# A change to a kernel

A Trainium2 kernel in Tile for eight cores. Each change is traced through the code before it is run; then its result is given, and at the end why.

## The inputs

From the reference program:

~~~python
kernel_name = 'mk_sandwich_d1_jaxref_r4_2397e0'
~~~

The reference program's inputs, by name, type and shape, before any split over the cores:

~~~text
L0_attn_h_t: bfloat16 [4, 2048, 512]
L0_attn_Wc: bfloat16 [512, 128]
L0_attn_bc: bfloat16 [128]
L0_attn_Wcq: bfloat16 [128, 512]
L0_attn_bcq: bfloat16 [512]
L0_attn_Wqr: bfloat16 [128, 256]
L0_attn_bqr: bfloat16 [256]
L0_attn_Wckv: bfloat16 [512, 128]
L0_attn_bckv: bfloat16 [128]
L0_attn_Wck: bfloat16 [128, 512]
L0_attn_bck: bfloat16 [512]
L0_attn_Wkr: bfloat16 [512, 256]
L0_attn_bkr: bfloat16 [256]
L0_attn_Wv: bfloat16 [128, 512]
L0_attn_bv: bfloat16 [512]
L0_attn_Wo: bfloat16 [512, 512]
L0_attn_bo: bfloat16 [512]
L0_ffn_gate_w: bfloat16 [64, 512]
L0_ffn_gate_up_proj: bfloat16 [64, 512, 384]
L0_ffn_down_proj: bfloat16 [64, 192, 512]
L0_ffn_shared_gate_w: bfloat16 [384, 512]
L0_ffn_shared_up_w: bfloat16 [384, 512]
L0_ffn_shared_down_w: bfloat16 [512, 384]
~~~

## The kernel

This version passes the check below.

~~~python
import numpy as np
import ml_dtypes
import concourse.bass as bass
import concourse.tile as tile
from concourse import mybir
from concourse.libnrt import get_dma_mask_from_physical, logical_to_physical_core_id, PhysicalAddress
BF = mybir.dt.bfloat16
F32 = mybir.dt.float32
I32 = mybir.dt.int32
ALU = mybir.AluOpType
ACTF = mybir.ActivationFunctionType
AX = mybir.AxisListType
GROUPS = [list(range(8))]
BIG = 1e15
SCALER = 1.0 / float(np.sqrt(48.0))
P = 128
NT = 8
EPS = 1e-5
def input_shard_spec():
    c8 = ("core_a", "core_b", "hbm")
    return {
        "L0_ffn_gate_up_proj": (c8, None, None),
        "L0_ffn_down_proj": (c8, None, None),
    }
def _consts():
    bf = ml_dtypes.bfloat16
    c = {}
    c["ident"] = np.eye(128)
    ind = np.zeros((128, 16, 4))
    for X in range(2):
        for r in range(4):
            ind[64 * X + 48 + r, :, r] = 1
    c["ind"] = ind.reshape(128, 64)
    sel = np.zeros((128, 16, 64))
    for h in range(16):
        for d in range(16):
            sel[(h % 6) * 16 + d, h, 32 + d] = 1
        for r in range(4):
            for r2 in range(4):
                if r2 != r:
                    sel[97 + r, h, 48 + r2] = -BIG
    c["sel"] = sel.reshape(128, 1024)
    ax = np.zeros((128, 1024))
    ax[96] = 1
    for r in range(4):
        ax[97 + r] = (np.arange(1024) % 4) == r
    c["ax"] = ax
    e0 = np.zeros((128, 128))
    e0[0] = 1
    c["e0"] = e0
    c["slt"] = np.triu(np.ones((128, 128)), 1)
    c["iota"] = np.tile(np.arange(128.0), (128, 1))
    seg = np.ones((128, 8, 64))
    seg[:, :, 0] = 0
    c["seg"] = seg.reshape(128, 512)
    c["pcol"] = np.arange(128.0).reshape(128, 1)
    names, off, parts = {}, 0, []
    for k, v in c.items():
        names[k] = (off, v.shape[1])
        off += v.shape[1]
        parts.append(v)
    return np.concatenate(parts, 1).astype(bf), names
def kernel(tc, ins, outs):
    nc = tc.nc
    out = outs[0][:, :, :]
    g = {k.replace("L0_attn_", "").replace("L0_ffn_", ""): v[tuple(slice(None) for _ in v.shape)] for k, v in ins.items()}
    x_in = g["h_t"].flatten_outer_dims().rearrange("(p T) f -> p T f", T=64)
    cdata, cn = _consts()
    cdram = nc.inline_tensor(cdata, name="cpack")
    sdata = np.stack([np.arange(128.0), np.arange(128.0) + 1, np.full(128, -0.5), np.full(128, EPS)], 1).astype(np.float32)
    sdram = nc.inline_tensor(sdata, name="cscol")
    v_dram = nc.dram_tensor("v_dram", [1024, 512], BF)
    o_dram = nc.dram_tensor("o_dram", [1024, 512], BF)
    xag = nc.dram_tensor("xag", [8, NT, P, 512], BF)
    part = nc.dram_tensor("part", [64 * P, 512], BF)
    part_rows = part[:, :]
    part4 = part[0:8192, :].rearrange("(r w p) f -> r w p f", r=8, p=P)
    from contextlib import ExitStack
    with ExitStack() as st:
        cp = st.enter_context(tc.tile_pool(name="const", bufs=1))
        wp = st.enter_context(tc.tile_pool(name="w", bufs=1))
        bp = st.enter_context(tc.tile_pool(name="big", bufs=1))
        sp = st.enter_context(tc.tile_pool(name="sm", bufs=4))
        tp = st.enter_context(tc.tile_pool(name="tmp", bufs=3))
        ep = st.enter_context(tc.tile_pool(name="exp", bufs=2))
        pst = st.enter_context(tc.tile_pool(name="pst", bufs=1, space=bass.MemoryType.PSUM))
        psm = st.enter_context(tc.tile_pool(name="psm", bufs=2, space=bass.MemoryType.PSUM))
        psb = st.enter_context(tc.tile_pool(name="psb", bufs=2, space=bass.MemoryType.PSUM))
        psg = st.enter_context(tc.tile_pool(name="psg", bufs=1, space=bass.MemoryType.PSUM))
        pid = nc.sync.partition_id()
        bufA = bp.tile([P, 2, NT, 512], BF, name="bufA", tag="A")
        x_sb = bufA[:, 0, :, :]
        xnT = bufA[:, 1, :, :].rearrange("p (k a) f -> p k (a f)", k=4)
        for w in range(0, NT, 2):
            nc.sync.dma_start(out=x_sb[:, w:w + 2, :], in_=x_in[:, bass.ds(pid * 8 + w, 2), :])
        call = cp.tile([P, cdata.shape[1]], BF, name="call")
        nc.scalar.dma_start(out=call[:, 0:128], in_=cdram[:, 0:128])
        scol = cp.tile([P, 4], F32, name="scol")
        nc.scalar.dma_start(out=scol[:], in_=sdram[:, :])
        C = {k: call[:, o:o + n] for k, (o, n) in cn.items()}
        ident = C["ident"]
        def load(name, shape, src, eng=nc.sync):
            t = wp.tile(shape, BF, name=name)
            eng.dma_start(out=t[:], in_=src)
            return t
        Wc = load("Wc", [P, 4, 128], g["Wc"].rearrange("(k p) n -> p k n", p=P), nc.scalar)
        Wckv = load("Wckv", [P, 4, 128], g["Wckv"].rearrange("(k p) n -> p k n", p=P), nc.scalar)
        Wkr = wp.tile([P, 4, 288], BF, name="Wkr")
        nc.gpsimd.memset(Wkr[:, :, 256:288], 0.0)
        nc.scalar.dma_start(out=Wkr[:, :, 0:256], in_=g["Wkr"].rearrange("(k p) n -> p k n", p=P))
        nc.scalar.dma_start(out=call[:, 128:], in_=cdram[:, 128:])
        nc.scalar.preload_act_table_set("natural_log_exp_and_others")
        Wv = load("Wv", [P, 512], g["Wv"][:, :])
        bvb = wp.tile([P, 512], BF, name="bvb")
        nc.gpsimd.memset(bvb[:], 0.0)
        nc.sync.dma_start(out=bvb[0:1, :], in_=g["bv"].rearrange("(o n) -> o n", o=1))
        WQ = wp.tile([P, 16, 64], BF, name="WQ")
        WK = wp.tile([P, 16, 64], BF, name="WK")
        nc.gpsimd.memset(WQ[:, :, 48:64], 0.0)
        nc.gpsimd.memset(WK[:, :, 32:64], 0.0)
        nc.sync.dma_start(out=WQ[:, :, 0:32], in_=g["Wcq"].rearrange("p (h d) -> p h d", h=16))
        nc.sync.dma_start(out=WQ[:, :, 32:48], in_=g["Wqr"].rearrange("p (h d) -> p h d", h=16))
        nc.sync.dma_start(out=WK[:, :, 0:32], in_=g["Wck"].rearrange("p (h d) -> p h d", h=16))
        SelA = C["sel"].rearrange("p (h d) -> p h d", h=16)
        nc.sync.dma_start(out=SelA[96:97, :, 0:32], in_=g["bck"].rearrange("(o h d) -> o h d", o=1, h=16))
        nc.sync.dma_start(out=SelA[96:97, :, 32:48], in_=g["bkr"].rearrange("(o h d) -> o h d", o=1, h=16))
        qb = wp.tile([P, 16], BF, name="qb")
        nc.gpsimd.memset(qb[:], 0.0)
        bcol = wp.tile([P, 2], BF, name="bcol")
        with nc.allow_non_contiguous_dma(reason="bias columns"):
            nc.sync.dma_start(out=bcol[:, 0:1], in_=g["bc"].rearrange("(p o) -> p o", o=1))
            nc.sync.dma_start(out=bcol[:, 1:2], in_=g["bckv"].rearrange("(p o) -> p o", o=1))
            for X in range(2):
                nc.sync.dma_start(out=qb[64 * X:64 * X + 32, :], in_=g["bcq"].rearrange("(h d) -> d h", h=16))
                nc.sync.dma_start(out=qb[64 * X + 32:64 * X + 48, :], in_=g["bqr"].rearrange("(h d) -> d h", h=16))
        Wo = load("Wo", [P, 4, 512], g["Wo"].rearrange("(k p) n -> p k n", p=P))
        bos = wp.tile([1, 512], BF, name="bos")
        nc.sync.dma_start(out=bos[:], in_=g["bo"].rearrange("(o n) -> o n", o=1))
        gw = load("gw", [64, 512], g["gate_w"][:, :])
        sgu = bp.tile([P, 6, 512], BF, name="sgu")
        nc.sync.dma_start(out=sgu[:, 0:3, :], in_=g["shared_gate_w"].rearrange("(c p) n -> p c n", p=P))
        nc.sync.dma_start(out=sgu[:, 3:6, :], in_=g["shared_up_w"].rearrange("(c p) n -> p c n", p=P))
        sdw = bp.tile([P, 4, 384], BF, name="sdw")
        nc.sync.dma_start(out=sdw[:], in_=g["shared_down_w"].rearrange("(c p) n -> p c n", p=P))
        zt = bp.tile([P, 512], BF, name="zt")
        nc.gpsimd.memset(zt[:], 0.0)
        def transpose4(dst, src, n=4, rows=P, eng=None):
            pt = pst.tile([P, 4, 128], BF, name="pt")
            for j in range(n):
                nc.tensor.transpose(pt[:, j, 0:rows], src[0:rows, j * 128:(j + 1) * 128], ident[0:rows, 0:rows])
            (eng or nc.vector.tensor_copy)(dst, pt[:, 0:n, 0:rows])
        def act_copy(o, i):
            nc.scalar.activation(o, i, ACTF.Copy)
        def rstd_of(src, mv, rs):
            st6 = sp.tile([P, 6], F32, name="st6")
            nc.vector.bn_stats(st6[:], src)
            nc.vector.bn_aggr(mv, st6[:])
            ve = sp.tile([P, 1], F32, name="ve")
            nc.vector.tensor_scalar(ve[:], mv[:, 1:2], EPS, None, ALU.add)
            nc.gpsimd.tensor_tensor(rs, ve[:], scol[:, 2:3], ALU.pow)
        def act_rstd(rs, var, scale):
            nc.scalar.activation(rs, var, ACTF.Ln, bias=scol[:, 3:4], scale=scale)
            nc.scalar.activation(rs, rs, ACTF.Exp, scale=-0.5)
        mvs = [None] * NT
        rss = [None] * NT
        for w in range(NT + 1):
            if w < NT:
                mvs[w] = sp.tile([P, 2], F32, name="mv")
                rss[w] = sp.tile([P, 1], F32, name="rs")
                st6 = sp.tile([P, 6], F32, name="st6")
                nc.vector.bn_stats(st6[:], x_sb[:, w, :])
                nc.vector.bn_aggr(mvs[w][:], st6[:])
                act_rstd(rss[w][:], mvs[w][:, 1:2], 1.0)
            if w:
                v = w - 1
                xn = tp.tile([P, 512], BF, name="xn", tag="xn")
                nc.vector.tensor_scalar(xn[:], x_sb[:, v, :], mvs[v][:, 0:1], rss[v][:], ALU.subtract, ALU.mult)
                transpose4(xnT[:, :, v * P:(v + 1) * P], xn[:], eng=act_copy if v % 2 else None)
        bcf = wp.tile([P, 2], F32, name="bcf")
        nc.vector.tensor_copy(bcf[:], bcol[:])
        QB = wp.tile([P, 16, 4], BF, name="QB")
        nc.vector.tensor_tensor(QB[:], C["ind"].rearrange("p (h r) -> p h r", h=16), qb[:].unsqueeze(2).to_broadcast([P, 16, 4]), ALU.add)
        cqT = bp.tile([P, 1024], BF, name="cqT")
        ckvT = bp.tile([P, 1024], BF, name="ckvT")
        krT = bp.tile([P, 3, 1024], BF, name="krT")
        nc.gpsimd.tensor_copy(krT[96:128, :, :], C["ax"][96:128, :].unsqueeze(1).to_broadcast([32, 3, 1024]))
        def latent(hh, which):
            sl = slice(hh * 512, hh * 512 + 512)
            pm = psm.tile([P, 512], F32, name="pm")
            if which < 2:
                W, M, c0 = (Wckv, Wc)[which], 128, 0
            else:
                W, M, c0 = Wkr, 96, 96 * (which - 2)
            for k in range(4):
                nc.tensor.matmul(pm[0:M, :], W[:, k, c0:c0 + M], xnT[:, k, sl], start=(k == 0), stop=(k == 3))
            if which == 0:
                nc.scalar.activation(ckvT[:, sl], pm[:], ACTF.Identity, bias=bcf[:, 1:2])
            elif which == 1:
                nc.scalar.activation(cqT[:, sl], pm[:], ACTF.Identity, bias=bcf[:, 0:1])
            else:
                nc.vector.tensor_copy(krT[0:96, which - 2, sl], pm[0:96, :])
        V2 = bp.tile([P, 128, 33], BF, name="V2", tag="s5")
        nc.gpsimd.memset(V2[:, :, 32:33], 1.0)
        vsrc = v_dram[:, :].rearrange("(g t) (j d) -> (t j) g d", t=8, j=16)
        for hh in range(2):
            latent(hh, 0)
            for w in range(4 * hh, 4 * hh + 4):
                pm = psm.tile([P, 512], F32, name="pm")
                nc.tensor.matmul(pm[:], ckvT[:, w * P:(w + 1) * P], Wv[:], start=True, stop=False)
                nc.tensor.matmul(pm[:], C["e0"], bvb[:], start=False, stop=True)
                vt = tp.tile([P, 512], BF, name="vt", tag="oT")
                (nc.vector.tensor_copy if w % 2 else act_copy)(vt[:], pm[:])
                nc.sync.dma_start(out=v_dram[w * P:(w + 1) * P, :], in_=vt[:])
            nc.sync.dma_start(out=V2[:, hh * 64:hh * 64 + 64, 0:32], in_=vsrc[:, hh * 64:hh * 64 + 64, :])
        for which in range(1, 5):
            for hh in range(2):
                latent(hh, which)
        GU = wp.tile([P, 8, 4, 384], BF, name="GU", tag="GU")
        DN = wp.tile([P, 8, 2, 512], BF, name="DN", tag="DN")
        for e in range(0, 8, 2):
            nc.sync.dma_start(out=GU[:, e:e + 2, :, :], in_=g["gate_up_proj"][e:e + 2].rearrange("e (k p) n -> p e k n", p=P))
            nc.sync.dma_start(out=DN[0:96, e:e + 2, :, :], in_=g["down_proj"][e:e + 2].rearrange("e (k p) n -> p e k n", p=96))
        pz = part[:, :].rearrange("(c p j) f -> c p j f", p=P, j=16)
        for c in range(pz.shape[0]):
            nc.sync.dma_start(out=pz[c], in_=zt[:].unsqueeze(1).to_broadcast([P, 16, 512]))
        qT = bp.tile([P, 512, 16], BF, name="qT", tag="s1")
        kT = bp.tile([P, 512, 16], BF, name="kT", tag="s2")
        for h2 in range(8):
            pq = psb.tile([P, 2, 512], F32, name="pb")
            for i in range(2):
                h = h2 * 2 + i
                for X in range(2):
                    nc.tensor.matmul(pq[64 * X:64 * X + 64, i, :], WQ[:, h, :], cqT[:, X * 512:X * 512 + 512], start=True, stop=True)
            nc.vector.tensor_tensor(qT[:, :, 2 * h2:2 * h2 + 2].rearrange("p (a r) h -> p h a r", r=4),
                                    pq[:].rearrange("p h (a r) -> p h a r", r=4),
                                    QB[:, 2 * h2:2 * h2 + 2, :].unsqueeze(2).to_broadcast([P, 2, 128, 4]), ALU.add)
            pk = psb.tile([P, 2, 512], F32, name="pb")
            for i in range(2):
                h = h2 * 2 + i
                for X in range(2):
                    o = pk[64 * X:64 * X + 64, i, :]
                    nc.tensor.matmul(o, WK[:, h, :], ckvT[:, X * 512:X * 512 + 512], start=True, stop=False)
                for X in range(2):
                    o = pk[64 * X:64 * X + 64, i, :]
                    nc.tensor.matmul(o, SelA[:, h, :], krT[:, h // 6, X * 512:X * 512 + 512], start=False, stop=True)
            act_copy(kT[:, :, 2 * h2:2 * h2 + 2].rearrange("p t h -> p h t"), pk[:])
        qf = qT[:].rearrange("p t h -> p (t h)")
        kf = kT[:].rearrange("p t h -> p (t h)")
        Pt = bp.tile([P, 2, 64, 64], BF, name="Pt", tag="s3")
        O_sb = bp.tile([P, 2, 2, 32, 32], BF, name="O_sb", tag="s4")
        units = [(0, 0), (0, 1), (1, 0), (1, 1)]
        mxs, mTs = [], []
        for n in range(4):
            mx = bp.tile([P, 64], BF, name=f"mx{n}")
            nc.gpsimd.memset(mx[:], 0.0)
            mxs.append(mx)
            mTs.append(bp.tile([P, 128], BF, name=f"mT{n}"))
        def s_part(n):
            X, u = units[n]
            rows = slice(64 * X, 64 * X + 64)
            for gb in (2 * u, 2 * u + 1):
                pscr = psb.tile([P, 2, 8, 64], F32, name="pb")
                for gi in range(16):
                    gg = gb * 16 + gi
                    for h in range(2):
                        b = (2 * gg + h) * 64
                        nc.tensor.matmul(pscr[64 * h:64 * h + 64, gi // 8, gi % 8, :], qf[rows, b:b + 64], kf[rows, b:b + 64], start=True, stop=True)
                nc.vector.tensor_reduce(mxs[n][:, gb * 16:gb * 16 + 16], pscr[:].rearrange("p a b c -> p (a b) c"), AX.X, ALU.max, negate=True)
        def sT_part(n):
            X, u = units[n]
            rows = slice(64 * X, 64 * X + 64)
            mT = mTs[n]
            pt = pst.tile([P, 4, 128], BF, name="pt")
            nc.tensor.transpose(pt[rows, 0, :], mxs[n][:], ident)
            nc.vector.tensor_copy(mT[rows, :], pt[rows, 0, :])
            for gb in (2 * u, 2 * u + 1):
                pscr = psb.tile([P, 2, 8, 64], F32, name="pb")
                for gi in range(16):
                    gg = gb * 16 + gi
                    col = 64 * X + gg
                    for h in range(2):
                        b = (2 * gg + h) * 64
                        nc.tensor.matmul(pscr[64 * h:64 * h + 64, gi // 8, gi % 8, :], kf[rows, b:b + 64], qf[rows, b:b + 64], start=True, stop=False)
                    for h in range(2):
                        nc.tensor.matmul(pscr[64 * h:64 * h + 64, gi // 8, gi % 8, :], ident[rows, col:col + 1].to_broadcast([64, 64]), mT[rows, 64 * h:64 * h + 64], start=False, stop=True)
                nc.scalar.activation(Pt[:, X, gb * 16:gb * 16 + 16, :], pscr[:].rearrange("p a b c -> p (a b) c"), ACTF.Exp, scale=SCALER)
        osink = o_dram[:, :].rearrange("(x gg gp h t) (i d) -> x gp (t i) h gg d", x=2, gg=32, gp=2, h=2, i=16)
        def av_part(n):
            X, u = units[n]
            for g0 in (32 * u, 32 * u + 16):
                pos = psb.tile([P, 2, 512], F32, name="pb")
                for gi in range(16):
                    gg = g0 + gi
                    for h in range(2):
                        rr = slice(64 * h, 64 * h + 64)
                        oo = 64 * (gi % 2)
                        c0 = (gi // 2) * 33
                        nc.tensor.matmul(pos[oo:oo + 64, h, c0:c0 + 33], Pt[rr, X, gg, :], V2[rr, X * 64 + gg, :], start=True, stop=True)
                pv = pos[:, :, 0:264].rearrange("p h (a b) -> p h a b", b=33)
                rc = sp.tile([P, 2, 8, 1], F32, name="rc")
                nc.vector.reciprocal(rc[:], pv[:, :, :, 32:33])
                nc.vector.tensor_tensor(O_sb[:, X, :, g0 // 2:g0 // 2 + 8, :], pv[:, :, :, 0:32], rc[:].to_broadcast([P, 2, 8, 32]), ALU.mult)
            if True:
                for gp in range(2):
                  for h in range(2):
                    nc.sync.dma_start(out=osink[X, gp, :, h, 16 * u:16 * u + 16, :], in_=O_sb[64 * gp:64 * gp + 64, X, h, 16 * u:16 * u + 16, :])
        s_part(0)
        s_part(1)
        sT_part(0)
        s_part(2)
        sT_part(1)
        av_part(0)
        s_part(3)
        sT_part(2)
        av_part(1)
        sT_part(3)
        av_part(2)
        av_part(3)
        gwT = wp.tile([P, 4, 64], BF, name="gwT")
        transpose4(gwT[:], gw[:], rows=64, eng=act_copy)
        wom = wp.tile([P, 4], F32, name="wom")
        nc.vector.tensor_reduce(wom[:], Wo[:], AX.X, ALU.add)
        nc.vector.tensor_scalar(wom[:], wom[:], 1.0 / 512, None, ALU.mult)
        for k in range(4):
            nc.vector.tensor_scalar(Wo[:, k, :], Wo[:, k, :], wom[:, k:k + 1], None, ALU.subtract)
        bom = wp.tile([1, 1], F32, name="bom")
        nc.vector.tensor_reduce(bom[:], bos[:], AX.X, ALU.add)
        nc.vector.tensor_scalar(bom[:], bom[:], 1.0 / 512, None, ALU.mult)
        bob = wp.tile([P, 512], BF, name="bob")
        nc.gpsimd.memset(bob[:], 0.0)
        nc.vector.tensor_scalar(bob[0:1, :], bos[:], bom[:], None, ALU.subtract)
        x12 = bp.tile([P, 2, NT, 512], BF, name="x12", tag="s1")
        x1, x2 = x12[:, 0, :, :], x12[:, 1, :, :]
        x2T = xnT
        Wsel = bp.tile([P, 8, NT, 8], BF, name="Wsel")
        sd = {}
        def st_a(w):
            om = tp.tile([P, 512], BF, name="om", tag="xn")
            nc.sync.dma_start(out=om[:], in_=o_dram[w * P:(w + 1) * P, :])
            oT = tp.tile([P, 4, 128], BF, name="oT", tag="oT")
            transpose4(oT[:], om[:])
            pm = psm.tile([P, 512], F32, name="pm")
            for k in range(4):
                nc.tensor.matmul(pm[:], oT[:, k, :], Wo[:, k, :], start=(k == 0), stop=False)
            nc.tensor.matmul(pm[:], C["e0"], bob[:], start=False, stop=True)
            ss = sp.tile([P, 1], F32, name="ss")
            jk = tp.tile([P, 512], BF, name="jk", tag="yn")
            nc.scalar.activation(jk[:], pm[:], ACTF.Square, accum_out=ss[:])
            rs = sp.tile([P, 1], F32, name="rsa")
            act_rstd(rs[:], ss[:], 1.0 / 512)
            sd[w] = (pm, rs)
        def st_b1(w):
            pm, rs = sd[w]
            nc.vector.scalar_tensor_tensor(x1[:, w, :], pm[:], rs[:], x_sb[:, w, :], ALU.mult, ALU.add)
            st6 = sp.tile([P, 6], F32, name="st6")
            nc.vector.bn_stats(st6[:], x1[:, w, :])
            mv = sp.tile([P, 2], F32, name="mv")
            nc.vector.bn_aggr(mv[:], st6[:])
            rs = sp.tile([P, 1], F32, name="rsb")
            act_rstd(rs[:], mv[:, 1:2], 1.0)
            sd[w] = (mv, rs)
        def st_b2(w):
            mv, rs = sd[w]
            nc.vector.tensor_scalar(x2[:, w, :], x1[:, w, :], mv[:, 0:1], rs[:], ALU.subtract, ALU.mult)
        def st_c(w):
            transpose4(x2T[:, :, w * P:(w + 1) * P], x2[:, w, :], eng=act_copy)
            pl = psg.tile([P, 64], F32, name="pl")
            for k in range(4):
                nc.tensor.matmul(pl[:], x2T[:, k, w * P:(w + 1) * P], gwT[:, k, :], start=(k == 0), stop=(k == 3))
            t8 = sp.tile([P, 8], F32, name="t8")
            nc.vector.max(t8[:], pl[:])
            nm = sp.tile([P, 1], F32, name="nm")
            nc.vector.tensor_scalar(nm[:], t8[:, 0:1], -1.0, None, ALU.mult)
            ex = sp.tile([P, 64], F32, name="ex")
            sm = sp.tile([P, 1], F32, name="smm")
            nc.scalar.activation(ex[:], pl[:], ACTF.Exp, bias=nm[:], accum_out=sm[:])
            sd[w] = (pl, t8, ex, sm)
        def st_d(w):
            pl, t8, ex, sm = sd[w]
            ri = sp.tile([P, 1], F32, name="ri")
            nc.vector.reciprocal(ri[:], sm[:])
            exn = sp.tile([P, 64], F32, name="exn")
            nc.vector.tensor_scalar(exn[:], ex[:], ri[:], 1e-30, ALU.mult, ALU.max)
            nc.vector.scalar_tensor_tensor(Wsel[:, :, w, :], pl[:].rearrange("p (a b) -> p a b", a=8), t8[:, 5:6],
                                           exn[:].rearrange("p (a b) -> p a b", a=8), ALU.is_ge, ALU.mult)
        for i in range(NT + 3):
            if i < NT:
                st_a(i)
            if 0 <= i - 1 < NT:
                st_b1(i - 1)
            if 0 <= i - 3 < NT:
                st_d(i - 3)
            if 0 <= i - 2 < NT:
                st_c(i - 2)
            if 0 <= i - 1 < NT:
                st_b2(i - 1)
        sguT = wp.tile([P, 4, 768], BF, name="sguT")
        for c in range(6):
            transpose4(sguT[:, :, c * 128:(c + 1) * 128], sgu[:, c, :], eng=act_copy)
        sdT = wp.tile([P, 3, 512], BF, name="sdT")
        for c in range(4):
            transpose4(sdT[:, :, c * 128:(c + 1) * 128], sdw[:, c, :], n=3, eng=act_copy)
        hsT = bp.tile([P, 3, 1024], BF, name="hsT", tag="s4")
        def shared_up(hh):
            sl = slice(hh * 512, hh * 512 + 512)
            for c in range(3):
                pgu = psb.tile([P, 2, 512], F32, name="pb")
                for u in range(2):
                    for k in range(4):
                        nc.tensor.matmul(pgu[:, u, :], sguT[:, k, (u * 3 + c) * 128:(u * 3 + c) * 128 + 128], x2T[:, k, sl], start=(k == 0), stop=(k == 3))
                sgs = tp.tile([P, 512], BF, name="sgs")
                nc.scalar.activation(sgs[:], pgu[:, 0, :], ACTF.Silu)
                nc.vector.tensor_tensor(hsT[:, c, sl], pgu[:, 1, :], sgs[:], ALU.mult)
        Wr = bp.tile([P, 8, 64], BF, name="Wr")
        with tc.collective(replica_groups=GROUPS, shared_outs=[xag[:, :, :, :], Wr[:]], sems=2) as cc:
            tot = 0
            for w in range(NT):
                tot += cc.remote_dma_broadcast_einops(xag[:, w, :, :], x2[:, w, :], remote_sem=cc.sems[0], repeat="R p f -> S R p f", exact_deps=True)
            n2 = cc.remote_dma_broadcast_einops(Wr[:], Wsel[:].rearrange("p s w e -> p s (w e)"), remote_sem=cc.sems[1], rearrange="R p S f -> S p R f")
            shared_up(0)
            cc.wait_inc(cc.sems[1], n2, acquire=[Wr[:]])
            cc.wait_inc(cc.sems[0], tot, acquire=[xag[:, :, :, :]])
        Rm = bp.tile([P, 8, 128], BF, name="Rm")
        Mc = bp.tile([P, 8, 64], BF, name="Mc")
        cl = bp.tile([P, 8, 64], BF, name="cl")
        nc.vector.tensor_copy(Rm[:, :, 64:128], Wr[:].rearrange("p r (w e) -> p e (r w)", w=8).rearrange("p e (r w) -> p e r w", r=8))
        nc.vector.tensor_scalar(Mc[:], Rm[:, :, 64:128], 0.0, None, ALU.is_gt)
        nc.vector.tensor_tensor_scan(cl[:].rearrange("p e t -> p (e t)"), C["seg"], Mc[:].rearrange("p e t -> p (e t)"), 0.0, ALU.mult, ALU.add)
        pp = psm.tile([P, 512], F32, name="pm")
        tot8 = bp.tile([P, 8], BF, name="tot8")
        nc.vector.tensor_copy(tot8[:], cl[:, :, 63])
        nc.tensor.matmul(pp[:, 0:8], C["slt"], tot8[:], start=True, stop=True)
        cprev = bp.tile([P, 8], F32, name="cprev")
        cend = bp.tile([P, 8], F32, name="cend")
        nc.vector.tensor_copy(cprev[:], pp[:, 0:8])
        nc.vector.tensor_tensor(cend[:], cprev[:], tot8[:], ALU.add)
        pr = psb.tile([P, 8, 128], F32, name="pb")
        pbase = psm.tile([P, 512], F32, name="pm")
        for e in range(8):
            lt = sp.tile([P, 128], BF, name="lt")
            nc.vector.tensor_scalar(lt[:], C["iota"], cend[:, e:e + 1], None, ALU.is_lt)
            oh = sp.tile([P, 128], BF, name="oh")
            nc.vector.scalar_tensor_tensor(oh[:], C["iota"], cprev[:, e:e + 1], lt[:], ALU.is_ge, ALU.mult)
            nc.vector.tensor_scalar(Rm[:, e, 0:64], cl[:, e, :], cprev[:, e:e + 1], 200.0, ALU.add, ALU.min)
            nc.tensor.matmul(pr[:, e, :], oh[:], Rm[:, e, :], start=True, stop=True)
            nc.tensor.matmul(pbase[:, e:e + 1], oh[:], C["pcol"], start=True, stop=True)
        loc = bp.tile([P, 8], F32, name="loc")
        wgt = bp.tile([P, 8], F32, name="wgt")
        idx = bp.tile([P, 8], I32, name="idx")
        cnt = bp.tile([P, 8, 64], BF, name="cnt")
        nc.vector.tensor_scalar(cnt[:], pr[:, :, 0:64], scol[:, 0:1], None, ALU.is_le)
        nc.vector.tensor_reduce(loc[:], cnt[:], AX.X, ALU.add)
        nc.vector.scalar_tensor_tensor(idx[:], loc[:], 128.0, pbase[:, 0:8], ALU.mult, ALU.add)
        Xe = bp.tile([P, 2, 8, 512], BF, name="Xe", tag="s2")
        Xg, eo = Xe[:, 0, :, :], Xe[:, 1, :, :]
        nc.gpsimd.memset(Xg, 0.0)
        xag_rows = xag[:, :, :, :].rearrange("r w p f -> (r w p) f")
        for e in range(8):
            nc.gpsimd.indirect_dma_start(out=Xg[:, e, :], out_offset=None, in_=xag_rows,
                                         in_offset=bass.IndirectOffsetOnAxis(ap=idx[:, e:e + 1], axis=0),
                                         bounds_check=8191, oob_is_err=False)
        wv = bp.tile([P, 8, 64], BF, name="wv")
        ce = bp.tile([P, 8, 64], BF, name="ce")
        nc.vector.tensor_scalar(ce[:], pr[:, :, 0:64], scol[:, 1:2], None, ALU.is_equal)
        nc.vector.tensor_tensor(wv[:], pr[:, :, 64:128], ce[:], ALU.mult)
        nc.vector.tensor_reduce(wgt[:], wv[:], AX.X, ALU.add)
        shared_up(1)
        for e in range(8):
            XT = ep.tile([P, 4, 128], BF, name="XT")
            transpose4(XT[:], Xg[:, e, :])
            ph = psm.tile([P, 4, 128], F32, name="pm")
            for c in range(4):
                for k in range(4):
                    nc.tensor.matmul(ph[0:96, c, :], GU[:, e, k, c * 96:c * 96 + 96], XT[:, k, :], start=(k == 0), stop=(k == 3))
            sg = ep.tile([96, 2, 128], BF, name="sg")
            nc.scalar.activation(sg[:], ph[0:96, 0:2, :], ACTF.Silu)
            hd = ep.tile([96, 2, 128], BF, name="hd")
            nc.vector.tensor_tensor(hd[:], ph[0:96, 2:4, :], sg[:], ALU.mult)
            pd = psm.tile([P, 512], F32, name="pm")
            for k in range(2):
                nc.tensor.matmul(pd[:], hd[:, k, :], DN[0:96, e, k, :], start=(k == 0), stop=(k == 1))
            nc.vector.tensor_scalar(eo[:, e, :], pd[:], wgt[:, e:e + 1], None, ALU.mult)
            nc.gpsimd.indirect_dma_start(out=part_rows, out_offset=bass.IndirectOffsetOnAxis(ap=idx[:, e:e + 1], axis=0),
                                         in_=eo[:, e, :], in_offset=None, compute_op=ALU.add, bounds_check=8191, oob_is_err=False)
        rxo = bp.tile([P, 2, NT, 512], BF, name="rxo", tag="s3")
        rt, xo = rxo[:, 0, :, :], rxo[:, 1, :, :]
        with tc.collective(replica_groups=GROUPS, shared_outs=[rt], shared_ins=[part_rows], sems=1) as cc:
            tot = 0
            for w in range(NT):
                tot += cc.remote_dma_broadcast_einops(rt[:, w, :], part4[:, w, :, :], remote_sem=cc.sems[0], reduce="R S p f -> S p f", op=ALU.add)
            cc.wait_inc(cc.sems[0], tot, acquire=[rt], acquire_for_writing=[part_rows])
        for w in range(NT):
            pm = psm.tile([P, 512], F32, name="pm")
            for c in range(3):
                nc.tensor.matmul(pm[:], hsT[:, c, w * P:(w + 1) * P], sdT[:, c, :], start=(c == 0), stop=False)
            nc.tensor.matmul(pm[:], ident, rt[:, w, :], start=False, stop=True)
            mv = sp.tile([P, 2], F32, name="mv")
            rs = sp.tile([P, 1], F32, name="rs")
            rstd_of(pm[:], mv[:], rs[:])
            yn = tp.tile([P, 512], BF, name="yn", tag="yn")
            nc.vector.tensor_scalar(yn[:], pm[:], mv[:, 0:1], rs[:], ALU.subtract, ALU.mult)
            nc.vector.tensor_tensor(xo[:, w, :], yn[:], x1[:, w, :], ALU.add)
        outf = out.flatten_outer_dims().rearrange("(p r w) f -> p r w f", p=P, r=8)
        ga = [bp.tile([P, 8, 2, 512], BF, name="ga0", tag="A"), wp.tile([P, 8, 2, 512], BF, name="ga1", tag="GU"),
              wp.tile([P, 8, 2, 512], BF, name="ga2", tag="DN"), bp.tile([P, 8, 2, 512], BF, name="ga3", tag="s2")]
        with tc.collective(replica_groups=GROUPS, shared_outs=[t[:] for t in ga], sems=4) as cc:
            for arm in tc.SwitchCoreId([mybir.EngineType.Pool, mybir.EngineType.SP], n=128):
                me = arm.logical % 8
                dst = logical_to_physical_core_id(arm.logical - me, arm.node_id_4, trn_type="TRN2")
                full = get_dma_mask_from_physical(int(arm) % 128, dst)
                pa = PhysicalAddress.from_phys(dst)
                srcs = [logical_to_physical_core_id(arm.logical - me + r, arm.node_id_4, trn_type="TRN2") for r in range(8)]
                total = sum(bin(get_dma_mask_from_physical(q, dst)).count("1") for q in srcs)
                for j in range(4):
                    cc.remote_dma(ga[j][:, me, :, :], xo[:, 2 * j:2 * j + 2, :], remote_sem=cc.sems[j], pid=pa.pnc, routing_id=pa.rid, dma_engine_mask=full)
                if me == 0:
                    for j in range(4):
                        cc.wait_inc(cc.sems[j], total, acquire=[ga[j][:]])
                        nc.sync.dma_start(out=outf[:, :, 2 * j:2 * j + 2, :], in_=ga[j][:])
~~~

## The check

Each version is built for the chip and then run in the instruction-level simulator with its race detector on. The run must end, and the outputs must be finite and agree with the reference within bounds. A version can fail by a data race, a semaphore race, a deadlock, NaN or inf, wrong values, a read of memory that it has not written, or a refusal by the build. The simulator fills memory that was never written with NaN and refuses most reads of bytes that still belong to an earlier tile. Tile gives a tile its slot at its first write; tiles of one tag take their slots in the order in which the code first writes them, while other ready work may be reordered; a deadlock over slots is found when the kernel is built. The race detector takes semaphore waits and drains, with what follows from them, as order. Queue order serves between TensorE's matmuls and transposes, except in the row-tile case below; on another engine it does not order a compute instruction's write after an earlier compute instruction's read, whatever the distance. It also counts as data races, when nothing orders them, two engines on one PSUM bank and 32-partition quadrant, reads included; two matmuls from different row tiles of one tiling mode into one bank and quadrant; and two Pool instructions in which different Q7 cores both read or both write the same 16 partitions, the cores being counted from each operand's start partition. A wait on an engine's compute instruction covers its earlier compute instructions. Most reads of SBUF or PSUM bytes last written under another tensor's name are refused, padding included.

## Change 1, to the kernel above

~~~diff
--- before.py
+++ after.py
@@ -16,6 +16,8 @@
 P = 128
 NT = 8
 EPS = 1e-5
+CAP = 64
+ROW = 520
 def input_shard_spec():
     c8 = ("core_a", "core_b", "hbm")
     return {
@@ -40,32 +42,36 @@
                 if r2 != r:
                     sel[97 + r, h, 48 + r2] = -BIG
     c["sel"] = sel.reshape(128, 1024)
-    ax = np.zeros((128, 1024))
-    ax[96] = 1
-    for r in range(4):
-        ax[97 + r] = (np.arange(1024) % 4) == r
-    c["ax"] = ax
     e0 = np.zeros((128, 128))
     e0[0] = 1
     c["e0"] = e0
     c["slt"] = np.triu(np.ones((128, 128)), 1)
-    c["iota"] = np.tile(np.arange(128.0), (128, 1))
+    c["iota"] = np.tile(np.arange(256.0), (128, 1))
+    c["ones"] = np.ones((128, 128))
     seg = np.ones((128, 8, 64))
     seg[:, :, 0] = 0
     c["seg"] = seg.reshape(128, 512)
+    seg16 = np.ones((128, 32, 16))
+    seg16[:, :, 0] = 0
+    c["seg16"] = seg16.reshape(128, 512)
     c["pcol"] = np.arange(128.0).reshape(128, 1)
     names, off, parts = {}, 0, []
     for k, v in c.items():
         names[k] = (off, v.shape[1])
         off += v.shape[1]
         parts.append(v)
-    return np.concatenate(parts, 1).astype(bf), names
+    ax = np.zeros((32, 3, 1024))
+    ax[0] = 1
+    for r in range(4):
+        ax[1 + r] = (np.arange(1024) % 4) == r
+    return np.concatenate(parts, 1).astype(bf), names, ax.astype(bf)
 def kernel(tc, ins, outs):
     nc = tc.nc
     out = outs[0][:, :, :]
     g = {k.replace("L0_attn_", "").replace("L0_ffn_", ""): v[tuple(slice(None) for _ in v.shape)] for k, v in ins.items()}
     x_in = g["h_t"].flatten_outer_dims().rearrange("(p T) f -> p T f", T=64)
-    cdata, cn = _consts()
+    cdata, cn, axd = _consts()
+    axdram = nc.inline_tensor(axd, name="caux")
     cdram = nc.inline_tensor(cdata, name="cpack")
     sdata = np.stack([np.arange(128.0), np.arange(128.0) + 1, np.full(128, -0.5), np.full(128, EPS)], 1).astype(np.float32)
     sdram = nc.inline_tensor(sdata, name="cscol")
@@ -74,6 +80,8 @@
     xag = nc.dram_tensor("xag", [8, NT, P, 512], BF)
     part = nc.dram_tensor("part", [64 * P, 512], BF)
     part_rows = part[:, :]
+    send = nc.dram_tensor("send", [8, 4, CAP, ROW], BF)
+    send_rows = send[:, :, :, :].rearrange("s j q f -> (s j q) f")
     part4 = part[0:8192, :].rearrange("(r w p) f -> r w p f", r=8, p=P)
     from contextlib import ExitStack
     with ExitStack() as st:
@@ -100,12 +108,12 @@
         C = {k: call[:, o:o + n] for k, (o, n) in cn.items()}
         ident = C["ident"]
         def load(name, shape, src, eng=nc.sync):
-            t = wp.tile(shape, BF, name=name)
+            t = wp.tile(shape, BF, name=name, tag=name)
             eng.dma_start(out=t[:], in_=src)
             return t
         Wc = load("Wc", [P, 4, 128], g["Wc"].rearrange("(k p) n -> p k n", p=P), nc.scalar)
         Wckv = load("Wckv", [P, 4, 128], g["Wckv"].rearrange("(k p) n -> p k n", p=P), nc.scalar)
-        Wkr = wp.tile([P, 4, 288], BF, name="Wkr")
+        Wkr = wp.tile([P, 4, 288], BF, name="Wkr", tag="Wkr")
         nc.gpsimd.memset(Wkr[:, :, 256:288], 0.0)
         nc.scalar.dma_start(out=Wkr[:, :, 0:256], in_=g["Wkr"].rearrange("(k p) n -> p k n", p=P))
         nc.scalar.dma_start(out=call[:, 128:], in_=cdram[:, 128:])
@@ -114,8 +122,8 @@
         bvb = wp.tile([P, 512], BF, name="bvb")
         nc.gpsimd.memset(bvb[:], 0.0)
         nc.sync.dma_start(out=bvb[0:1, :], in_=g["bv"].rearrange("(o n) -> o n", o=1))
-        WQ = wp.tile([P, 16, 64], BF, name="WQ")
-        WK = wp.tile([P, 16, 64], BF, name="WK")
+        WQ = wp.tile([P, 16, 64], BF, name="WQ", tag="WQ")
+        WK = wp.tile([P, 16, 64], BF, name="WK", tag="WK")
         nc.gpsimd.memset(WQ[:, :, 48:64], 0.0)
         nc.gpsimd.memset(WK[:, :, 32:64], 0.0)
         nc.sync.dma_start(out=WQ[:, :, 0:32], in_=g["Wcq"].rearrange("p (h d) -> p h d", h=16))
@@ -137,12 +145,12 @@
         bos = wp.tile([1, 512], BF, name="bos")
         nc.sync.dma_start(out=bos[:], in_=g["bo"].rearrange("(o n) -> o n", o=1))
         gw = load("gw", [64, 512], g["gate_w"][:, :])
-        sgu = bp.tile([P, 6, 512], BF, name="sgu")
+        sgu = bp.tile([P, 6, 512], BF, name="sgu", tag="sgu")
         nc.sync.dma_start(out=sgu[:, 0:3, :], in_=g["shared_gate_w"].rearrange("(c p) n -> p c n", p=P))
         nc.sync.dma_start(out=sgu[:, 3:6, :], in_=g["shared_up_w"].rearrange("(c p) n -> p c n", p=P))
         sdw = bp.tile([P, 4, 384], BF, name="sdw")
         nc.sync.dma_start(out=sdw[:], in_=g["shared_down_w"].rearrange("(c p) n -> p c n", p=P))
-        zt = bp.tile([P, 512], BF, name="zt")
+        zt = bp.tile([P, ROW], BF, name="zt")
         nc.gpsimd.memset(zt[:], 0.0)
         def transpose4(dst, src, n=4, rows=P, eng=None):
             pt = pst.tile([P, 4, 128], BF, name="pt")
@@ -180,10 +188,9 @@
         nc.vector.tensor_copy(bcf[:], bcol[:])
         QB = wp.tile([P, 16, 4], BF, name="QB")
         nc.vector.tensor_tensor(QB[:], C["ind"].rearrange("p (h r) -> p h r", h=16), qb[:].unsqueeze(2).to_broadcast([P, 16, 4]), ALU.add)
-        cqT = bp.tile([P, 1024], BF, name="cqT")
-        ckvT = bp.tile([P, 1024], BF, name="ckvT")
-        krT = bp.tile([P, 3, 1024], BF, name="krT")
-        nc.gpsimd.tensor_copy(krT[96:128, :, :], C["ax"][96:128, :].unsqueeze(1).to_broadcast([32, 3, 1024]))
+        lat = bp.tile([P, 5, 1024], BF, name="lat", tag="lat")
+        cqT, ckvT, krT = lat[:, 0, :], lat[:, 1, :], lat[:, 2:5, :]
+        nc.scalar.dma_start(out=krT[96:128, :, :], in_=axdram[:, :, :])
         def latent(hh, which):
             sl = slice(hh * 512, hh * 512 + 512)
             pm = psm.tile([P, 512], F32, name="pm")
@@ -220,9 +227,9 @@
         for e in range(0, 8, 2):
             nc.sync.dma_start(out=GU[:, e:e + 2, :, :], in_=g["gate_up_proj"][e:e + 2].rearrange("e (k p) n -> p e k n", p=P))
             nc.sync.dma_start(out=DN[0:96, e:e + 2, :, :], in_=g["down_proj"][e:e + 2].rearrange("e (k p) n -> p e k n", p=96))
-        pz = part[:, :].rearrange("(c p j) f -> c p j f", p=P, j=16)
-        for c in range(pz.shape[0]):
-            nc.sync.dma_start(out=pz[c], in_=zt[:].unsqueeze(1).to_broadcast([P, 16, 512]))
+        zf = send_rows.rearrange("(c p q) f -> c p (q f)", c=2, p=P)
+        for c in range(2):
+            nc.sync.dma_start(out=zf[c].rearrange("p (a b) -> p a b", b=ROW), in_=zt[:].unsqueeze(1).to_broadcast([P, 8, ROW]))
         qT = bp.tile([P, 512, 16], BF, name="qT", tag="s1")
         kT = bp.tile([P, 512, 16], BF, name="kT", tag="s2")
         for h2 in range(8):
@@ -408,7 +415,7 @@
                 for u in range(2):
                     for k in range(4):
                         nc.tensor.matmul(pgu[:, u, :], sguT[:, k, (u * 3 + c) * 128:(u * 3 + c) * 128 + 128], x2T[:, k, sl], start=(k == 0), stop=(k == 3))
-                sgs = tp.tile([P, 512], BF, name="sgs")
+                sgs = tp.tile([P, 512], BF, name="sgs", tag="xn")
                 nc.scalar.activation(sgs[:], pgu[:, 0, :], ACTF.Silu)
                 nc.vector.tensor_tensor(hsT[:, c, sl], pgu[:, 1, :], sgs[:], ALU.mult)
         Wr = bp.tile([P, 8, 64], BF, name="Wr")
@@ -420,7 +427,8 @@
             shared_up(0)
             cc.wait_inc(cc.sems[1], n2, acquire=[Wr[:]])
             cc.wait_inc(cc.sems[0], tot, acquire=[xag[:, :, :, :]])
-        Rm = bp.tile([P, 8, 128], BF, name="Rm")
+        Rm = wp.tile([P, 8, 192], BF, name="Rm", tag="WQ")
+        oh8 = wp.tile([P, 8, 128], BF, name="oh8", tag="WK")
         Mc = bp.tile([P, 8, 64], BF, name="Mc")
         cl = bp.tile([P, 8, 64], BF, name="cl")
         nc.vector.tensor_copy(Rm[:, :, 64:128], Wr[:].rearrange("p r (w e) -> p e (r w)", w=8).rearrange("p e (r w) -> p e r w", r=8))
@@ -438,12 +446,12 @@
         pbase = psm.tile([P, 512], F32, name="pm")
         for e in range(8):
             lt = sp.tile([P, 128], BF, name="lt")
-            nc.vector.tensor_scalar(lt[:], C["iota"], cend[:, e:e + 1], None, ALU.is_lt)
-            oh = sp.tile([P, 128], BF, name="oh")
-            nc.vector.scalar_tensor_tensor(oh[:], C["iota"], cprev[:, e:e + 1], lt[:], ALU.is_ge, ALU.mult)
+            nc.vector.tensor_scalar(lt[:], C["iota"][:, 0:128], cend[:, e:e + 1], None, ALU.is_lt)
+            oh = oh8[:, e, :]
+            nc.vector.scalar_tensor_tensor(oh, C["iota"][:, 0:128], cprev[:, e:e + 1], lt[:], ALU.is_ge, ALU.mult)
             nc.vector.tensor_scalar(Rm[:, e, 0:64], cl[:, e, :], cprev[:, e:e + 1], 200.0, ALU.add, ALU.min)
-            nc.tensor.matmul(pr[:, e, :], oh[:], Rm[:, e, :], start=True, stop=True)
-            nc.tensor.matmul(pbase[:, e:e + 1], oh[:], C["pcol"], start=True, stop=True)
+            nc.tensor.matmul(pr[:, e, :], oh, Rm[:, e, 0:128], start=True, stop=True)
+            nc.tensor.matmul(pbase[:, e:e + 1], oh, C["pcol"], start=True, stop=True)
         loc = bp.tile([P, 8], F32, name="loc")
         wgt = bp.tile([P, 8], F32, name="wgt")
         idx = bp.tile([P, 8], I32, name="idx")
@@ -451,8 +459,9 @@
         nc.vector.tensor_scalar(cnt[:], pr[:, :, 0:64], scol[:, 0:1], None, ALU.is_le)
         nc.vector.tensor_reduce(loc[:], cnt[:], AX.X, ALU.add)
         nc.vector.scalar_tensor_tensor(idx[:], loc[:], 128.0, pbase[:, 0:8], ALU.mult, ALU.add)
-        Xe = bp.tile([P, 2, 8, 512], BF, name="Xe", tag="s2")
-        Xg, eo = Xe[:, 0, :, :], Xe[:, 1, :, :]
+        Xe = bp.tile([P, 8 * 512 + 8 * ROW], BF, name="Xe", tag="s2")
+        Xg = Xe[:, 0:8 * 512].rearrange("p (e f) -> p e f", e=8)
+        eo = Xe[:, 8 * 512:].rearrange("p (e f) -> p e f", e=8)
         nc.gpsimd.memset(Xg, 0.0)
         xag_rows = xag[:, :, :, :].rearrange("r w p f -> (r w p) f")
         for e in range(8):
@@ -464,9 +473,57 @@
         nc.vector.tensor_scalar(ce[:], pr[:, :, 0:64], scol[:, 1:2], None, ALU.is_equal)
         nc.vector.tensor_tensor(wv[:], pr[:, :, 64:128], ce[:], ALU.mult)
         nc.vector.tensor_reduce(wgt[:], wv[:], AX.X, ALU.add)
+        Kt = wp.tile([P, 32, 16], BF, name="Kt", tag="Wc")
+        ql = wp.tile([P, 32, 16], BF, name="ql", tag="Wckv")
+        kp = bp.tile([P, 8, 64], BF, name="kp")
+        nc.vector.scalar_tensor_tensor(kp[:], Rm[:, :, 0:64], 128.5, Mc[:], ALU.is_lt, ALU.mult)
+        nc.vector.tensor_copy(Kt[:].rearrange("p a (e t) -> p a e t", e=8), kp[:].rearrange("p e (a t) -> p a e t", t=2))
+        nc.vector.tensor_tensor_scan(ql[:].rearrange("p a b -> p (a b)"), C["seg16"], Kt[:].rearrange("p a b -> p (a b)"), 0.0, ALU.mult, ALU.add)
+        qt = bp.tile([P, 32], BF, name="qt")
+        nc.vector.tensor_copy(qt[:], ql[:, :, 15])
+        pq2 = psm.tile([P, 512], F32, name="pm")
+        nc.tensor.matmul(pq2[:, 0:32], C["slt"], qt[:], start=True, stop=True)
+        nc.tensor.matmul(pq2[:, 32:64], C["ones"], qt[:], start=True, stop=True)
+        qp = bp.tile([P, 32], F32, name="qp")
+        nc.vector.tensor_scalar(qp[:], pq2[:, 0:32], 200.0, None, ALU.min)
+        fmax = bp.tile([P, 1], F32, name="fmax")
+        nc.vector.tensor_reduce(fmax[:], pq2[:, 32:64], AX.X, ALU.max)
+        fl = bp.tile([P, 2], BF, name="fl")
+        nc.vector.tensor_scalar(fl[:], fmax[:].to_broadcast([P, 2]), CAP + 0.5, None, ALU.is_gt)
+        nc.vector.tensor_tensor(Rm[:, :, 128:192].rearrange("p e (a t) -> p a e t", t=2), ql[:].rearrange("p a (e t) -> p a e t", e=8),
+                                qp[:].unsqueeze(2).unsqueeze(3).to_broadcast([P, 32, 8, 2]), ALU.add)
+        pq3 = psm.tile([P, 8, 64], F32, name="pm")
+        for e in range(8):
+            nc.tensor.matmul(pq3[:, e, :], oh8[:, e, :], Rm[:, e, 128:192], start=True, stop=True)
+        qsel = wp.tile([P, 8, 64], F32, name="qsel", tag="Wkr")
+        q1 = bp.tile([P, 8], F32, name="q1")
+        nc.vector.tensor_tensor(qsel[:], pq3[:], ce[:], ALU.mult)
+        nc.vector.tensor_reduce(q1[:], qsel[:], AX.X, ALU.add)
+        tt = bp.tile([P, 8], F32, name="tt")
+        nc.vector.tensor_reduce(tt[:], cnt[:].rearrange("p e (a t) -> p e a t", t=2)[:, :, :, 1], AX.X, ALU.add)
+        par = bp.tile([P, 8], F32, name="par")
+        nc.vector.scalar_tensor_tensor(par[:], tt[:], -2.0, loc[:], ALU.mult, ALU.add)
+        nc.vector.scalar_tensor_tensor(eo[:, :, 512], par[:], 128.0, pbase[:, 0:8], ALU.mult, ALU.add)
+        ovm = bp.tile([P, 8], F32, name="ovm")
+        nc.vector.tensor_scalar(ovm[:], q1[:], CAP + 0.5, 65536.0, ALU.is_gt, ALU.mult)
+        q1m = bp.tile([P, 8], F32, name="q1m")
+        nc.vector.tensor_scalar(q1m[:], q1[:], 1.0, -1.0, ALU.max, ALU.add)
+        nc.vector.tensor_tensor(q1m[:], q1m[:], ovm[:], ALU.add)
+        ridx = bp.tile([P, 8], I32, name="ridx")
+        nc.vector.scalar_tensor_tensor(ridx[:], tt[:], float(CAP), q1m[:], ALU.mult, ALU.add)
+        lidx = bp.tile([P, 8], F32, name="lidx")
+        nc.vector.scalar_tensor_tensor(lidx[:], loc[:], 128.0, pbase[:, 0:8], ALU.mult, ALU.add)
+        oidx = bp.tile([P, 8], I32, name="oidx")
+        nc.vector.scalar_tensor_tensor(oidx[:], lidx[:], 65536.0, ovm[:], ALU.add, ALU.subtract)
+        flr = bp.tile([P, 8, 2], BF, name="flr")
+        with tc.collective(replica_groups=GROUPS, shared_outs=[flr[:]], sems=1) as cc:
+            nf = cc.remote_dma_broadcast_einops(flr[:], fl[:], remote_sem=cc.sems[0], repeat="R p f -> S p R f")
+            cc.wait_inc(cc.sems[0], nf, acquire=[flr[:]])
+        anyf = bp.tile([1, 1], I32, name="anyf")
+        nc.vector.tensor_reduce(anyf[:], flr[0:1, :, :].rearrange("p r t -> p (r t)"), AX.X, ALU.max)
         shared_up(1)
         for e in range(8):
-            XT = ep.tile([P, 4, 128], BF, name="XT")
+            XT = ep.tile([P, 4, 128], BF, name="XT", tag="XT")
             transpose4(XT[:], Xg[:, e, :])
             ph = psm.tile([P, 4, 128], F32, name="pm")
             for c in range(4):
@@ -479,27 +536,52 @@
             pd = psm.tile([P, 512], F32, name="pm")
             for k in range(2):
                 nc.tensor.matmul(pd[:], hd[:, k, :], DN[0:96, e, k, :], start=(k == 0), stop=(k == 1))
-            nc.vector.tensor_scalar(eo[:, e, :], pd[:], wgt[:, e:e + 1], None, ALU.mult)
-            nc.gpsimd.indirect_dma_start(out=part_rows, out_offset=bass.IndirectOffsetOnAxis(ap=idx[:, e:e + 1], axis=0),
-                                         in_=eo[:, e, :], in_offset=None, compute_op=ALU.add, bounds_check=8191, oob_is_err=False)
-        rxo = bp.tile([P, 2, NT, 512], BF, name="rxo", tag="s3")
-        rt, xo = rxo[:, 0, :, :], rxo[:, 1, :, :]
-        with tc.collective(replica_groups=GROUPS, shared_outs=[rt], shared_ins=[part_rows], sems=1) as cc:
-            tot = 0
-            for w in range(NT):
-                tot += cc.remote_dma_broadcast_einops(rt[:, w, :], part4[:, w, :, :], remote_sem=cc.sems[0], reduce="R S p f -> S p f", op=ALU.add)
-            cc.wait_inc(cc.sems[0], tot, acquire=[rt], acquire_for_writing=[part_rows])
-        for w in range(NT):
-            pm = psm.tile([P, 512], F32, name="pm")
-            for c in range(3):
-                nc.tensor.matmul(pm[:], hsT[:, c, w * P:(w + 1) * P], sdT[:, c, :], start=(c == 0), stop=False)
-            nc.tensor.matmul(pm[:], ident, rt[:, w, :], start=False, stop=True)
-            mv = sp.tile([P, 2], F32, name="mv")
-            rs = sp.tile([P, 1], F32, name="rs")
-            rstd_of(pm[:], mv[:], rs[:])
-            yn = tp.tile([P, 512], BF, name="yn", tag="yn")
-            nc.vector.tensor_scalar(yn[:], pm[:], mv[:, 0:1], rs[:], ALU.subtract, ALU.mult)
-            nc.vector.tensor_tensor(xo[:, w, :], yn[:], x1[:, w, :], ALU.add)
+            nc.vector.tensor_scalar(eo[:, e, 0:512], pd[:], wgt[:, e:e + 1], None, ALU.mult)
+            nc.gpsimd.indirect_dma_start(out=send_rows, out_offset=bass.IndirectOffsetOnAxis(ap=ridx[:, e:e + 1], axis=0),
+                                         in_=eo[:, e, :], in_offset=None, bounds_check=8 * 4 * CAP - 1, oob_is_err=False)
+        rt = bp.tile([P, NT, 512], BF, name="rt", tag="sgu")
+        nc.vector.memset(rt[:], 0.0)
+        recv = bp.tile([P, 4, 4, ROW], BF, name="recv", tag="s3")
+        with tc.collective(replica_groups=GROUPS, shared_outs=[recv[:]], sems=4) as cc:
+            incs = [cc.remote_dma_broadcast_einops(recv[:, j, :, :], send[:, j, :, :].rearrange("s (k i) f -> s k i f", k=4), remote_sem=cc.sems[j],
+                                                   rearrange="R S k i f -> S (R i) k f") for j in range(4)]
+            for j in range(4):
+                cc.wait_inc(cc.sems[j], incs[j], acquire=[recv[:, j, :, :]])
+        fv = nc.gpsimd.value_load(anyf[0:1, 0:1], min_val=0, max_val=1)
+        for case in tc.Switch({mybir.EngineType.Pool: fv}, 2):
+            if case == 1:
+                for c in range(4):
+                    nc.gpsimd.dma_start(out=part[c * 2048:(c + 1) * 2048, :].rearrange("(p j) f -> p j f", p=P),
+                                        in_=zt[:, 0:512].unsqueeze(1).to_broadcast([P, 16, 512]))
+                for e in range(8):
+                    nc.gpsimd.indirect_dma_start(out=part_rows, out_offset=bass.IndirectOffsetOnAxis(ap=oidx[:, e:e + 1], axis=0),
+                                                 in_=eo[:, e, 0:512], in_offset=None, compute_op=ALU.add, bounds_check=8191, oob_is_err=False)
+                with tc.collective(replica_groups=GROUPS, shared_outs=[rt[:]], shared_ins=[part_rows], sems=1) as cc:
+                    tot = 0
+                    for w in range(NT):
+                        tot += cc.remote_dma_broadcast_einops(rt[:, w, :], part4[:, w, :, :], remote_sem=cc.sems[0], reduce="R S p f -> S p f", op=ALU.add)
+                    cc.wait_inc(cc.sems[0], tot, acquire=[rt[:]], acquire_for_writing=[part_rows])
+        xo = bp.tile([P, NT, 512], BF, name="xo", tag="lat")
+        for j in range(4):
+            cf = sp.tile([P, 4], F32, name="cf")
+            nc.vector.tensor_copy(cf[:], recv[:, j, :, 512])
+            ohc = ep.tile([P, 4, 256], BF, name="ohc", tag="XT")
+            for k in range(4):
+                nc.vector.tensor_scalar(ohc[:, k, :], C["iota"], cf[:, k:k + 1], None, ALU.is_equal)
+            for t in range(2):
+                w = 2 * j + t
+                pm = psm.tile([P, 512], F32, name="pm")
+                for c in range(3):
+                    nc.tensor.matmul(pm[:], hsT[:, c, w * P:(w + 1) * P], sdT[:, c, :], start=(c == 0), stop=False)
+                for k in range(4):
+                    nc.tensor.matmul(pm[:], ohc[:, k, t * 128:t * 128 + 128], recv[:, j, k, 0:512], start=False, stop=False)
+                nc.tensor.matmul(pm[:], ident, rt[:, w, :], start=False, stop=True)
+                mv = sp.tile([P, 2], F32, name="mv")
+                rs = sp.tile([P, 1], F32, name="rs")
+                rstd_of(pm[:], mv[:], rs[:])
+                yn = tp.tile([P, 512], BF, name="yn", tag="yn")
+                nc.vector.tensor_scalar(yn[:], pm[:], mv[:, 0:1], rs[:], ALU.subtract, ALU.mult)
+                nc.vector.tensor_tensor(xo[:, w, :], yn[:], x1[:, w, :], ALU.add)
         outf = out.flatten_outer_dims().rearrange("(p r w) f -> p r w f", p=P, r=8)
         ga = [bp.tile([P, 8, 2, 512], BF, name="ga0", tag="A"), wp.tile([P, 8, 2, 512], BF, name="ga1", tag="GU"),
               wp.tile([P, 8, 2, 512], BF, name="ga2", tag="DN"), bp.tile([P, 8, 2, 512], BF, name="ga3", tag="s2")]
~~~

### Trace

1. Hunks in order.
 - `CAP = 64`, `ROW = 520` are added. `ax` leaves the packed constants and becomes `axdram` [32, 3, 1024]; `iota` grows to 256, and `ones` and `seg16` are added.
 - DRAM `send` [8, 4, 64, 520] is added, viewed as 2048 rows.
 - Explicit tags go on `Wc`, `Wckv`, `Wkr`, `WQ`, `WK` and `sgu`; `zt` grows to 520 columns.
 - `cqT`, `ckvT` and `krT` become slices of `lat`; the Pool copy into `krT` becomes a DMA on the ACT queue.
 - Zeroing of `part` at the start is replaced by zeroing of `send`.
 - `sgs` moves to tag `xn`, `Rm` (192 wide) to `WQ`, `oh8` to `WK`.
 - `Xe` becomes flat, 4096 + 8*520 elements, still tag `s2`.
 - A block computes per-destination slots: `Kt`, `ql`, `pq2`, `pq3`, `ridx`, `oidx`, and flags exchanged through `flr`.
 - The expert output is scattered as 520-element rows into `send`; `recv` takes tag `s3`, `rt` takes `sgu`, `xo` takes `lat`.
 - A `tc.Switch` holds the overflow path; the final loop combines by one-hot matmuls.

2. Does SBUF still fit? Bytes per partition, rounded to 32.
 - const: 2881*2 gives 5792, plus 32 = 5824.
 - w: Wc 1024, Wckv 1024, Wkr 2304, Wv 1024, bvb 1024, WQ tag 3072, WK tag 2048, small 64, Wo 4096, bos 1024, gw 1024, bcf and QB 160, GU 24576, DN 16384, gwT 512, wom and bom 64, bob 1024, sguT 6144, sdT 3072. Sum 69664.
 - big: A 16384, sgu tag 8192, sdw 3072, zt 1056, lat 10240, V2 8448, s1 16384, s2 16512, s3 16640, s4 8192, mx and mT 1536, eight 1024-byte tiles 8192, small ones 768. Sum 115616.
 - sm 4*1216 = 4864; tmp 3*3072 = 9216; exp 2*(2048+512+512) = 6144.
 - The total is 211328. The Trainium skill's SBUF page leaves about 208 KiB after the descriptor scratch, so it fits by about 1,500 bytes.

3. Constants. `iota` reaches 255, which bf16 holds exactly. Its first users now slice `C["iota"][:, 0:128]`, so shapes agree. `axdram` rows 0..4 land on partitions 96..100 and rows 5..31 are zero, as the old `ax` rows did. `krT[96:128]` is three runs of 1024 against a [32, 3, 1024] source. `latent` writes `krT[0:96]`, so all 128 rows are written before `SelA` matmuls read them.

4. Zeroing of `send`: `zf` splits 2048 rows as c=2, p=128, q=8, each row group 4160 elements, viewed as 8 by 520. `zt` is memset over all 520 columns. Two DMAs cover all rows, so rows that no scatter reaches are still written.

5. PSUM tag `pm`, two slots. In order: `pp`, `pbase`, `pq2`, `pq3`. `pbase` is still read by `eo[:, :, 512]` and by `lidx`. Could this cycle? `pq2` takes the slot of `pp`, which ends at `cprev`. `pq3` needs either the slot of `pq2`, freed by `qp` and `fmax`, or that of `pbase`, whose readers need `par` and `loc`, neither of which depends on `pq3`. Whichever slot it gets, no cycle arises.

6. Index arithmetic. Destination a = s*4+j with pairs of t: `kp` column 64 splits as 32 by 2, `Kt` is [P, 32, 16], and `ql[:, :, 15]` is the count per destination. `slt` gives the prefix over partitions and `ones` the total. `tt` counts odd boundaries, that is floor(loc/2), so `ridx` = tt*64 + q-1, agreeing with `send` [8, 4, 64]. `par` is loc - 2*tt, giving 0 or 1, and column 512 holds par*128 + p, at most 255. Each DVE instruction here has at most one PSUM tensor input (`pq3` with `ce`, `pbase` with `par`), as the PSUM page requires.

7. Reused tags before the scatter. `Rm` columns 64:128, 0:64 and 128:192 are each written under that name before being read. `oh8[:, e, :]` is written before each matmul. `qsel`, `Kt` and `ql` are written whole before their reads.

8. Now the scatter source. The tile is `Xe = bp.tile([P, 8 * 512 + 8 * ROW], BF, name="Xe", tag="s2")`, 8256 elements, with `eo = Xe[:, 8 * 512:]` viewed [P, 8, 520]. Which lines write `Xe`?
 - `nc.gpsimd.memset(Xg, 0.0)` and the gathers: elements 0..4095 only.
 - `eo[:, :, 512]`: one element per e.
 - `nc.vector.tensor_scalar(eo[:, e, 0:512], ...)`: columns 0..511.
 Columns 513..519 have no writer. The reader is `in_=eo[:, e, :]` into `send_rows`, whose rows are 520 wide, so all 520 columns are read.
 - e = 0: the unwritten elements are 4096+513..4096+519 = 4609..4615, bytes 9218..9231. The slot `s2` earlier held `kT`, 512*16*2 = 16384 bytes, written in full by `act_copy(kT...)`. These bytes were last written under `kT`.
 - e = 3: elements 6169..6175, bytes 12338..12351, also `kT` bytes.
 - e = 7: elements 8249..8255, bytes 16498..16511, beyond the 16384 of `kT`; these were never written at all by any printed line.

9. Could anything spare that read? The skipping of out-of-range `ridx` rows drops only overflow and unused list entries; valid rows still carry full 520-element sources. That no later matmul consumes columns 513..519 (`recv[:, j, k, 0:512]` and `[..., 512]` alone are used) does not help, because the check refuses the read itself, padding included. The memset of `zt` fills `send`, not `eo`. So the first scatter, at e = 0, reads another tile's bytes on every core and every schedule.

10. Remaining places, briefly. `recv` gets 4 row groups of 16 per sender: (R i) = 8*16 = 128 partitions, k = 4, agreeing with [P, 4, 520]. `rt` is memset before the Switch, so the final `ident` matmul has data when case 0 is taken. `part` is zeroed and used only in case 1. How the Switch pairs a collective inside an arm is not printed. `xo` in `lat` follows the last readers of `ckvT` and `krT`. None of these comes before step 8's read.

11. Weighing. The SBUF total is tight but under the limit, so a build refusal is a small residual risk, as is the unseen handling of the collective within the Switch. The fault met on every schedule is the 520-column read of `eo` with seven columns per expert unwritten: stale `kT` bytes for e = 0, never-written bytes at e = 7. The forecast is a refused read at the first scatter into `send`.

Verdict before the run: it reads memory that it has not written, or goes out of bounds (chance of passing: 5 in 100).

### Result

The version read memory that it had not written, or went out of bounds.

~~~text
concourse.bass_interp.WorkerFailure: Worker process crashed during simulation: 6 (exit code 1)
Worker 6 raised RuntimeError: Attempt to read data for sbuf tensor Xe_2318 (id: 234) accessed memory that's potentially conflicting with
- kT_431 (line 234, id: 71)
~~~

## Trying a fix

Step 8 found the refused read: `Xe_2318` is the source `eo[:, e, :]` and `kT_431` the earlier holder of `s2`, whose bytes lie under columns 513 to 519. A repair can write those seven columns. Besides, `ce` also matches unselected entries after a pick, so `q1` sums several slots; multiplying by `kp` keeps one.

~~~diff
--- before.py
+++ after.py
@@ -464,4 +464,5 @@
         eo = Xe[:, 8 * 512:].rearrange("p (e f) -> p e f", e=8)
         nc.gpsimd.memset(Xg, 0.0)
+        nc.gpsimd.memset(eo[:, :, 513:ROW], 0.0)
         xag_rows = xag[:, :, :, :].rearrange("r w p f -> (r w p) f")
         for e in range(8):
@@ -493,4 +494,5 @@
         nc.vector.tensor_tensor(Rm[:, :, 128:192].rearrange("p e (a t) -> p a e t", t=2), ql[:].rearrange("p a (e t) -> p a e t", e=8),
                                 qp[:].unsqueeze(2).unsqueeze(3).to_broadcast([P, 32, 8, 2]), ALU.add)
+        nc.vector.tensor_tensor(Rm[:, :, 128:192], Rm[:, :, 128:192], kp[:], ALU.mult)
         pq3 = psm.tile([P, 8, 64], F32, name="pm")
         for e in range(8):
~~~

The memset covers columns 513 to 519, so with column 512 and the expert output every element of each 520-wide source row is written under `Xe`. No space is added. Multiplying by `kp` leaves one nonzero slot per list entry, at most 216 and exact in bf16, so destinations stay distinct. The remaining risk is what the first refusal hid: the collective inside the Switch arm and the flag exchange, neither reached yet. Chance of passing: 70 in 100.

The patched version passed the check.

The pass confirms both lines together; neither was run alone, and the patched version was not run on a chip. The patch cures the refused read and corrects the slot sum, and gives up no part of the change. The forecast's "neither reached yet" is unsupported for the flag exchange: the `flr` collective stands before the scatter in the code, and the scatter does not depend on it. Which Switch arm ran is not printed.

## Why change 1 failed

The deciding rule is the check's: most reads of SBUF or PSUM bytes last written under another tensor's name are refused, padding included. The kernel before the change scattered 512-wide rows, each written in full.

A second fault lay in the code behind the refusal, though no run showed its effect. A sum of slots over matching columns gives a slot number only if every match but one holds zero. `wgt` had that from the zero weights of unselected entries; the new columns of `Rm` did not, until the multiply by `kp`.

A chip would not be harmed by the unwritten padding, by the code: the seven columns travel to `recv`, but only `recv[:, j, k, 0:512]` and `recv[:, j, :, 512]` are used. So the added memset matters to the check alone and changes no value that is used; of the two added lines only the multiply by `kp` changes such values. Not run on a chip.

The trace in hindsight. The forecast was right. Step 8 decided it by listing the writers of `Xe` against the 520-column read, and step 9 closed the escape through skipped rows. Two side claims are false, one in step 6 and one in step 9; the verdict rests on neither. Step 6 takes q as the slot when it says that `ridx` = tt*64 + q-1 agrees with `send`, but in the failing code `q1` sums every match, because `cl` stays level after a hit. A sum above 64 then puts a valid entry out of range too, against step 9's "drops only overflow and unused list entries". The failing run computed `ridx` before the scatter, which needs it, but stopped at the scatter's read, so it never showed what these indices do to the output.

Step 11's doubt about a build refusal is settled: the message comes from simulation, so the build accepted the version. Step 10's about the Switch is settled only in part: the patched version keeps the same Switch lines and passes, but the arm that its run took is not printed.

To carry over. When a row is widened past its payload and a DMA takes the whole row, list the writer of every padding column under that tile's name, above all when the tile reuses another's slot. When a sum is used to pick one value, check that every other match contributes zero.
